# A change to a kernel

A Trainium2 kernel in raw Bass. Each change is traced through the code before it is run; then its result is given, and at the end why.

## The inputs

From the reference program:

~~~python
kernel_name = 'mk_audio_tower_d1_tok_aud1d512_r4_1fe26c'
~~~

The reference program's inputs, by name, type and shape:

~~~text
x: float32 [64, 5000]
L0_tok_weight: float32 [16, 5000, 128]
L0_tok_bias: float32 [16, 128]
L0_tok_mask: float32 [5000, 128]
L0_attn_gamma: float32 [128]
L0_attn_w_qkv: float32 [128, 1536]
L0_attn_b_qkv: float32 [1536]
L0_attn_w_a: float32 [128, 512]
L0_attn_b_a: float32 [512]
L0_attn_w_out: float32 [512, 128]
L0_attn_b_out: float32 [128]
L0_ffn_Ws: float32 [128, 8]
L0_ffn_bs: float32 [8]
L0_ffn_W1: float32 [8, 128, 512]
L0_ffn_b1: float32 [8, 512]
L0_ffn_W2: float32 [8, 512, 128]
L0_ffn_b2: float32 [8, 128]
~~~

## The kernel

This version passes the check below. Parts that the changes do not touch are left out, as marked.

~~~python
from contextlib import ExitStack
import concourse.bass as bass
from concourse import mybir
F32 = mybir.dt.float32
BF16 = mybir.dt.bfloat16
I32 = mybir.dt.int32
ALU = mybir.AluOpType
ACT = mybir.ActivationFunctionType
AX = mybir.AxisListType
P = 128
B = 64
E = 16
G = 5000
D = 128
HEADS = 8
DH = 64
INNER = HEADS * DH
HP = HEADS // 2
NX = 8
F = 512
FC = F // P
LN_EPS = 1e-5
NORM_FLOOR = 1e-12
SCALE = DH ** -0.5
A_FLOOR = 1e-10
INV_FLOOR = 1e-8
EH = E // 2
GT = G // P
GREM = G - GT * P
TC = 2
NCH = -(-(GT + 1) // TC)
SLOT = EH * TC * D
NSLOT = 5
UB = 16
NU = B // UB
NT = 2 * NU
NTOK = B * E
HTOK = NTOK // 2
TILES = NTOK // P + NX - 1
ROW = D + 4
NCONST = 14
NO_TOKEN = 4096.0
AHEAD = {"norm": 2, "gates": 3, "values": 2, "first": 2, "pair0": 2, "pair1": 2, "pair2": 2, "pair3": 1,
         "project": 2}
LEAD = 1
B1 = slice(0, F)
B2 = slice(F, F + D)
BV = slice(F + D, F + D + INNER)
BO = slice(F + D + INNER, F + D + INNER + D)
NBIAS = F + D + INNER + D
def build(nc, x_t, weight, tok_bias, mask, gamma, w_qkv, bq, bk, b_v, w_a, ba, w_out, b_out,
          w_s, b_s, w1, b1, w2, b2, out):
    ctx = ExitStack()
    with ctx:
        def sb(name, shape, dt=F32):
            return ctx.enter_context(nc.sbuf_tensor(name, shape, dt))
        def sem(name):
            return ctx.enter_context(nc.semaphore(name))
# ... lines 59 to 64 left out
        wqkv_sb = sb("wqkv_sb", [P, 3 * INNER])
# ... lines 66 to 68 left out
        bq_sb = sb("bq_sb", [P, HP])
# ... lines 70 to 77 left out
        sel0 = sb("sel0", [3 * NX, P], BF16)
        ones_bf = sb("ones_bf", [P, P], BF16)
        earlier = sb("earlier", [P, P], BF16)
        keep = sb("keep", [P, 2, P])
# ... lines 82 to 84 left out
        base = sb("base", [P, NX])
        steps = sb("steps", [P, NX])
        before = sb("before", [P, NX, NX])
# ... lines 88 to 102 left out
        xnT = sb("xnT", [P, HTOK])
        gl = sb("gl", [P, HP, HTOK])
        cum = sb("cum", [P, HP, HTOK])
        ginv = sb("ginv", [P, HP, HTOK])
        kraw = sb("kraw", [P, 2, HTOK])
        qraw = sb("qraw", [P, 2, HTOK])
        ks = sb("ks", [P, 2, HP, HTOK])
        qs = sb("qs", [P, 2, HTOK])
        vv = sb("vv", [P, 2, NU, INNER])
        att = sb("att", [P, 4, 2, HTOK])
        aoT = sb("aoT", [P, HP, HTOK])
# ... lines 114 to 127 left out
        first = sb("first", [P, NX])
# ... lines 129 to 137 left out
        bias_b = sb("bias_b", [3 * NX, NBIAS], BF16)
        pick = sb("pick", [3 * NX, TILES, P], BF16)
        srow = ks[:, :, :, :].rearrange("p a b c -> p (a b c)")[:, 0:TILES * ROW].rearrange("p (t r) -> p t r", r=ROW)
# ... lines 141 to 149 left out
        bank = [ctx.enter_context(nc.psum_tensor(f"bank{i}", [P, 512], F32)) for i in range(8)]
        h_rows = nc.dram_tensor("h_rows", [2, B, EH * D], F32, kind="Internal").ap()
        sorted_rows = nc.dram_tensor("sorted_rows", [TILES * P, ROW], F32, kind="Internal").ap()
# ... lines 153 to 170 left out
        const_pool = sem("const_pool")
# ... lines 172 to 183 left out
        gate_exp = sem("gate_exp")
# ... lines 185 to 190 left out
        v_ps = sem("v_ps")
        v_done = sem("v_done")
        k_ps = sem("k_ps")
        k_raw = sem("k_raw")
        q_raw = sem("q_raw")
        k_done = sem("k_done")
        q_ps = sem("q_ps")
        q_done = sem("q_done")
        sim_ps = sem("sim_ps")
        att_done = sem("att_done")
        ao_ps = sem("ao_ps")
        ao_done = sem("ao_done")
# ... lines 203 to 231 left out
        def rows_of(c):
            ts = (GT - 1, GT) if c == 0 else range(TC * (c - 1), TC * c)
            return [(t, P if t < GT else GREM) for t in ts]
        def slot_in_count(n):
            total = 0
            for m in range(n % NSLOT, n + 1, NSLOT):
                h, c = divmod(m, NCH)
                dmas = 2 if c == 0 else 1
                total += 16 * dmas * (2 if h == 0 else 1)
            return total
        def masked_count(n):
            return sum(3 if m % NCH == 0 else 2 for m in range(n + 1))
        def chunk_view(n):
            return ring[:, n % NSLOT, :].rearrange("p (e t d) -> p e t d", e=EH, t=TC)
# ... lines 246 to 251 left out
        class Ahead:
            def __init__(self):
                self.next = NCH
            def after(self, stage, half):
                n0 = self.next
                if half == 0:
                    count = AHEAD[stage] if stage != "route" else 2 * NCH - n0
                    self.next = min(2 * NCH, n0 + count)
                return range(n0, self.next)
        def sim_group(half, hp, key_half):
            return hp if half == 0 else HP + 2 * hp + key_half
        def group_reader(n):
            return n + 1 if n < HP else HP + (n - HP) // 2 + 1
        @block.sync
        def _(sp):
            def load_chunk(n):
                half, c = divmod(n, NCH)
                s = slot_in[n % NSLOT]
                if n >= NSLOT:
                    sp.wait_ge(used, n - NSLOT + 1)
                ts = [t for t, k in rows_of(c) if k == P]
                t0, t1 = ts[0], ts[-1] + 1
                v = chunk_view(n)
                if half == 0:
                    sp.dma_start(maskt[:, t0:t1, :], m_main[:, t0:t1, :]).then_inc(s, 16)
                sp.dma_start(v[:, :, 0:t1 - t0, :], w_main[:, half * EH:(half + 1) * EH, t0:t1, :]).then_inc(s, 16)
                if c == 0:
                    if half == 0:
                        sp.dma_start(maskt[0:GREM, GT, :], m_rest).then_inc(s, 16)
                    sp.dma_start(v[0:GREM, :, 1, :], w_rest[:, half * EH:(half + 1) * EH, :]).then_inc(s, 16)
            for n in range(2 * NCH):
                load_chunk(n)
                if n == 0:
                    sp.dma_start(xT[0:GREM, GT, :], x_rest).then_inc(x_in, 16)
                    sp.dma_start(xT[:, 0:GT, :], x_main).then_inc(x_in, 16)
                if n == NCH - 1:
                    sp.dma_start(wa_sb[:], w_a).then_inc(wa_in, 16)
                    sp.dma_start(wqkv_sb[:, 2 * INNER:3 * INNER], w_qkv[:, 2 * INNER:3 * INNER]).then_inc(wv_in, 16)
                if n == NCH:
                    sp.dma_start(wqkv_sb[:, 0:2 * INNER], w_qkv[:, 0:2 * INNER]).then_inc(wqk_in, 16)
                    sp.dma_start(wout_sb[:], w_out.rearrange("(c p) d -> p c d", p=P)).then_inc(wout_in, 16)
                if n == NCH + 8:
                    sp.wait_ge(const_pool, NCONST)
                    sp.dma_start(sorted_rows.rearrange("(t p) r -> p t r", p=P),
                                 zero_row[:].rearrange("p (a r) -> p a r", a=1).broadcast_to([P, TILES, ROW]))\
                        .then_inc(zeroed, 16)
            sp.wait_ge(used, 2 * NCH)
            sp.dma_start(w1_sb.rearrange("p (e f) -> p e f", e=NX), w1.rearrange("e d f -> d e f")).then_inc(w1_in, 16)
            sp.dma_start(w2_sb.rearrange("p (e f) -> p e f", e=NX),
                         w2.rearrange("e (p c) d -> p e (c d)", c=FC)).then_inc(w2_in, 16)
            sp.wait_ge(spread, 16 * NT)
            sp.wait_ge(ao_ps, 2 * HP)
            for j in range(TILES):
                if j >= 4:
                    sp.wait_ge(srow_in[j % 4], 16 * (j // 4))
                sp.dma_start(srow[:, j, :], sorted_rows[j * P:(j + 1) * P, :]).then_inc(srow_in[j % 4], 16)
        @block.gpsimd
        def _(pool):
            count = [0]
            def link(ins):
                count[0] += 1
                ins.then_inc(pool_step, 1)
                pool.wait_ge(pool_step, count[0])
            link(nc.gpsimd.memset(ident[:], 0.0))
            nc.gpsimd.affine_select(out=ident[:], in_=ident[:], compare_op=ALU.not_equal, fill=1.0, base=0,
                                    pattern=[[-1, P]], channel_multiplier=1).then_inc(const_pool, 1)
            nc.gpsimd.memset(ones_bf[:], 1.0).then_inc(const_pool, 1)
            nc.gpsimd.memset(pow_half[:], -0.5).then_inc(const_pool, 1)
            link(nc.gpsimd.memset(earlier[:], 1.0))
            nc.gpsimd.affine_select(out=earlier[:], in_=earlier[:], compare_op=ALU.is_gt, fill=0.0, base=0,
                                    pattern=[[1, P]], channel_multiplier=-1).then_inc(const_pool, 1)
            link(nc.gpsimd.memset(keep[:], SCALE))
            for s in range(2):
                v = keep[:, s, :].rearrange("p (b e) -> p b e", e=EH)
                link(nc.gpsimd.affine_select(out=v, in_=v, compare_op=ALU.is_ge, fill=0.0, base=0,
                                             pattern=[[-EH, UB], [0, EH]], channel_multiplier=1))
                link(nc.gpsimd.affine_select(out=v, in_=v, compare_op=ALU.is_ge, fill=0.0, base=EH - 1,
                                             pattern=[[EH, UB], [0, EH]], channel_multiplier=-1))
            nc.gpsimd.affine_select(out=keep[:, 0, :], in_=keep[:, 0, :], compare_op=ALU.is_ge, fill=0.0, base=0,
                                    pattern=[[1, P]], channel_multiplier=-1).then_inc(const_pool, 1)
            link(nc.gpsimd.memset(restart[:], 1.0))
            nc.gpsimd.memset(restart[:].rearrange("p (b e) -> p b e", e=EH)[:, :, 0:1], 0.0).then_inc(const_pool, 1)
            small = dict(allow_small_or_imprecise_dtypes=True)
            nc.gpsimd.iota(rev[:], [[-1, NX]], base=NX, channel_multiplier=0, **small).then_inc(const_pool, 1)
            nc.gpsimd.iota(steps[:], [[P, NX]], base=0, channel_multiplier=0, **small).then_inc(const_pool, 1)
            nc.gpsimd.iota(tile_no[:], [[1, TILES]], base=0, channel_multiplier=0, **small).then_inc(const_pool, 1)
            nc.gpsimd.iota(pidx[:], [[0, 1]], base=0, channel_multiplier=1).then_inc(const_pool, 1)
            link(nc.gpsimd.memset(before[:], 1.0))
            nc.gpsimd.affine_select(out=before[:], in_=before[:], compare_op=ALU.is_gt, fill=0.0, base=0,
                                    pattern=[[1, NX], [-1, NX]], channel_multiplier=0).then_inc(const_pool, 1)
            link(nc.gpsimd.memset(part[:], 1.0))
            link(nc.gpsimd.affine_select(out=part[:, 0:3], in_=part[:, 0:3], compare_op=ALU.is_ge, fill=0.0, base=0,
# ... lines 344 to 375 left out
        def _(act):
# ... lines 377 to 392 left out
            for half in range(2):
# ... lines 394 to 399 left out
                def gate(g):
                    act.wait_ge(gate_cum, 2 * half + g + 1)
                    nc.scalar.activation(gl[:, 2 * g:2 * g + 2, :], cum[:, 2 * g:2 * g + 2, :], ACT.Exp, scale=-1.0)\
                        .then_inc(gate_a, 1)
                    act.wait_ge(gate_cap, 2 * half + g + 1)
                    nc.scalar.activation(ginv[:, 2 * g:2 * g + 2, :], ginv[:, 2 * g:2 * g + 2, :], ACT.Exp)\
                        .then_inc(gate_inv, 1)
                def gate_log(g):
                    act.wait_ge(gate_clip, 2 * half + g + 1)
                    nc.scalar.activation(gl[:, 2 * g:2 * g + 2, :], gl[:, 2 * g:2 * g + 2, :], ACT.Ln)\
                        .then_inc(gate_ln, 1)
                def values(u):
                    act.wait_ge(v_ps, half * NU + u + 1)
                    nc.scalar.activation(vv[:, half, u, :], bank[2 + u % 2][:], ACT.Copy).then_inc(v_done, 1)
                def key_query(hp):
                    i = half * HP + hp
                    act.wait_ge(k_ps, i + 1)
                    if i >= 2:
                        act.wait_ge(k_done, i - 1)
                    nc.scalar.activation(kraw[:, i % 2, :], bank[2][:], ACT.Identity, bias=bk_sb[:, hp:hp + 1])\
                        .then_inc(k_raw, 1)
                    act.wait_ge(q_ps, i + 1)
                    if i >= 2:
                        act.wait_ge(q_done, i - 1)
                    nc.scalar.activation(qraw[:, i % 2, :], bank[3][:], ACT.Identity, bias=bq_sb[:, hp:hp + 1])\
                        .then_inc(q_raw, 1)
                for hp in range(HP):
                    act.wait_ge(gate_ps, half * HP + hp + 1)
# ... lines 428 to 431 left out
                    nc.scalar.activation(gl[:, hp, :], bank[4 + hp][:], ACT.Exp, scale=-1.0,
                                         bias=nba_sb[:, hp:hp + 1]).then_inc(gate_exp, 1)
                gate_log(0)
                gate_log(1)
# ... lines 436 to 443 left out
                for hp in range(HP):
                    if hp + 2 < HP:
                        key_query(hp + 2)
                    i = half * HP + hp
                    act.wait_ge(ao_ps, i + 1)
                    if half and hp == 0:
                        act.wait_ge(y_ps, half)
                    nc.scalar.activation(aoT[:, hp, :], bank[1][:], ACT.Copy).then_inc(ao_done, 1)
                act.wait_ge(h1T_ps, half + 1)
                nc.scalar.activation(h1T[:], bank[1][:], ACT.Copy).then_inc(h1T_done, 1)
                act.wait_ge(lm_done, half + 1)
                nc.scalar.activation(ex[:], lg[:], ACT.Exp).then_inc(ex_done, 1)
            def take_xT(j):
                act.wait_ge(sxT_ps, j + 1)
                if j >= 4:
                    act.wait_ge(hid_ps, j - 3)
                nc.scalar.activation(sxT[:, j % 4, :], bank[j % 2][:, 0:P], ACT.Copy).then_inc(sxT_done, 1)
            take_xT(0)
            take_xT(1)
# ... lines 463 to 470 left out
        def _(dve):
            count = [0]
            ahead = Ahead()
            def link(ins):
                count[0] += 1
                ins.then_inc(dve_step, 1)
                dve.wait_ge(dve_step, count[0])
            def mask_chunk(n):
                half, c = divmod(n, NCH)
                dve.wait_ge(slot_in[n % NSLOT], slot_in_count(n))
                v = chunk_view(n)
                ts = [t for t, k in rows_of(c) if k == P]
                t0, w = ts[0], len(ts)
                for s in range(2):
                    part_v = v[:, s * NU:(s + 1) * NU, 0:w, :]
                    m = maskt[:, t0:t0 + w, :].rearrange("p (a t) d -> p a t d", a=1).broadcast_to([P, NU, w, D])
                    nc.vector.tensor_tensor(part_v, part_v, m, ALU.mult).then_inc(masked, 1)
                if c == 0:
                    part_v = v[0:GREM, :, 1, :]
                    m = maskt[0:GREM, GT:GT + 1, :].broadcast_to([GREM, EH, D])
                    nc.vector.tensor_tensor(part_v, part_v, m, ALU.mult).then_inc(masked, 1)
# ... lines 492 to 547 left out
            for half in range(2):
                def after(stage):
                    for n in ahead.after(stage, half):
                        if n + LEAD < 2 * NCH:
                            mask_chunk(n + LEAD)
                dve.wait_ge(used, NCH * (half + 1))
                if half:
                    dve.wait_ge(h_out, 32)
# ... lines 556 to 563 left out
                for u in range(NU):
                    nc.vector.tensor_scalar(xn[:, u, :], hraw[:, u, :], mv[:, u, 0:1], scale[:, u:u + 1],
                                            ALU.subtract, ALU.mult).then_inc(xn_done, 1)
                if half == 0:
                    for n in range(NCH, NCH + LEAD):
                        mask_chunk(n)
                after("norm")
                for g in range(2):
                    gs = gl[:, 2 * g:2 * g + 2, :]
                    dve.wait_ge(gate_exp, half * HP + 2 * g + 2)
                    nc.vector.tensor_scalar(gs, gs, 1.0, 1.0 / A_FLOOR, ALU.add, ALU.min).then_inc(gate_clip, 1)
                after("gates")
                for g in range(2):
# ... lines 577 to 589 left out
                    if half:
                        dve.wait_ge(k_done, HP)
                    nc.vector.tensor_scalar_min(ginv[:, 2 * g:2 * g + 2, :], cs, 40.0).then_inc(gate_cap, 1)
                after("values")
                def scaled_key_query(hp):
                    i = half * HP + hp
                    dve.wait_ge(k_raw, i + 1)
                    dve.wait_ge(gate_inv, 2 * half + hp // 2 + 1)
                    nc.vector.scalar_tensor_tensor(ks[:, half, hp, :], ginv[:, hp, :], 1.0 / INV_FLOOR, kraw[:, i % 2, :],
                                                   ALU.min, ALU.mult).then_inc(k_done, 1)
                    dve.wait_ge(q_raw, i + 1)
                    if i >= 2:
                        dve.wait_ge(sim_ps, sim_group((i - 2) // HP, (i - 2) % HP, (i - 2) // HP) + 1)
                    nc.vector.tensor_tensor(qs[:, i % 2, :], qraw[:, i % 2, :], gl[:, hp, :], ALU.mult).then_inc(q_done, 1)
                def mask_scores(hp):
                    for key_half in range(half + 1):
                        n = sim_group(half, hp, key_half)
                        dve.wait_ge(sim_ps, n + 1)
                        if n >= 4:
                            dve.wait_ge(ao_ps, group_reader(n - 4))
                        m = keep[:, int(key_half < half), :].rearrange("p (a i) -> p a i", a=1).broadcast_to([P, NU, P])
                        for odd in range(2):
                            nc.vector.tensor_tensor(att[:, n % 4, odd, :].rearrange("p (u i) -> p u i", u=NU),
                                                    bank[4 + 2 * (n % 2) + odd][:].rearrange("p (u i) -> p u i", u=NU),
                                                    m, ALU.mult).then_inc(att_done, 1)
# ... lines 615 to 635 left out
                def over_x(ap):
                    return ap.rearrange("p (u a) -> p u a", a=1).broadcast_to([P, NU, NX])
                def over_u(ap):
                    return ap.rearrange("p (a x) -> p a x", a=1).broadcast_to([P, NU, NX])
# ... lines 640 to 655 left out
            def over_t(ap):
                return ap.rearrange("p (a x) -> p a x", a=1).broadcast_to([P, NT, NX])
# ... lines 658 to 680 left out
            def normalise(j):
                dve.wait_ge(srow_in[j % 4], 16 * (j // 4 + 1))
                if j >= 4:
                    dve.wait_ge(sxT_ps, j - 3)
                nc.vector.tensor_scalar(sx[:, j % 4, :], srow[:, j, 0:D], srow[:, j, D:D + 1], srow[:, j, D + 1:D + 2],
                                        ALU.subtract, ALU.mult).then_inc(sx_done, 1)
            dve.wait_ge(owner_done, 1)
            owner = [dve.value_load(owner_i[0:1, j:j + 1], min_val=0, max_val=NX - 1) for j in range(TILES)]
            def take_weights(j):
                if j == 0:
                    dve.wait_ge(w1_in, 16)
                    dve.wait_ge(w2_in, 16)
                if j >= 3:
                    dve.wait_ge(hid_ps, j - 2)
                    dve.wait_ge(ffn_ps, j - 2)
                nc.vector.tensor_copy(w1_now[j % 3], w1_sb[:, bass.ds(owner[j] * F, F)]).then_inc(w_now, 1)
                nc.vector.tensor_copy(w2_now[j % 3], w2_sb[:, bass.ds(owner[j] * F, F)]).then_inc(w_now, 1)
            def finish(j):
                dve.wait_ge(ffn_ps, j + 1)
                if j >= 4:
                    dve.wait_ge(stored[j % 4], 16 * (j // 4))
                nc.vector.scalar_tensor_tensor(fin[:, j % 4, :], bank[6 + j % 2][:, 0:D], srow[:, j, D + 2:D + 3],
                                               srow[:, j, 0:D], ALU.mult, ALU.add).then_inc(fin_done, 1)
            take_weights(0)
            take_weights(1)
            normalise(0)
            normalise(1)
            for j in range(TILES + 1):
                if j + 2 < TILES:
                    normalise(j + 2)
                    take_weights(j + 2)
                if j == 0:
                    for k in range(4):
                        dve.wait_ge(srow_in[k], 16 * len(range(k, TILES, 4)))
                    link(nc.vector.tensor_scalar_add(dest_f[:], srow[:, :, D + 3], NO_TOKEN))
                    nc.vector.tensor_copy(dest[:], dest_f[:]).then_inc(dest_done, 1)
                if j >= 1:
                    finish(j - 1)
        @block.tensor
        def _(pe):
            ahead = Ahead()
            def multiply_chunk(n):
                half, c = divmod(n, NCH)
                if n == NCH:
                    pe.wait_ge(raw_done, 1)
                pe.wait_ge(masked, masked_count(n))
                v = chunk_view(n)
                for i, (t, k) in enumerate(rows_of(c)):
                    for s in range(2):
                        mm = nc.tensor.matmul(bank[0][s * B:(s + 1) * B, :], xT[0:k, t, :],
                                              v[0:k, s * NU:(s + 1) * NU, i, :],
                                              start=(t == GT - 1), stop=(t == GT - 2), tile_position=(0, s * B))
                mm.then_inc(used, 1)
            pe.wait_ge(x_in, 32)
            for n in range(NCH):
# ... lines 736 to 743 left out
            for half in range(2):
                def after(stage):
                    for n in ahead.after(stage, half):
                        multiply_chunk(n)
# ... lines 748 to 755 left out
                if half:
                    pe.wait_ge(att_done, 2 * HP)
                pe.wait_ge(wa_in, 16)
                for hp in range(HP):
# ... lines 760 to 763 left out
                for u in range(NU):
                    i = half * NU + u
                    if u >= 2:
                        pe.wait_ge(v_done, i - 1)
                    elif half:
                        pe.wait_ge(h1_done if u == 0 else lm_done, half)
                    nc.tensor.matmul(bank[2 + u % 2][:], xnT[:, u * P:(u + 1) * P], wqkv_sb[:, 2 * INNER:3 * INNER],
                                     start=True, stop=False)
                    nc.tensor.matmul(bank[2 + u % 2][:], sel0[:], bias_b[:, BV], start=False, stop=True).then_inc(v_ps, 1)
                def keys_queries(hp):
                    i = half * HP + hp
                    if hp == 0:
                        pe.wait_ge(v_done, (half + 1) * NU)
                    else:
                        pe.wait_ge(k_raw, i)
                    nc.tensor.matmul(bank[2][:], wqkv_sb[:, INNER + hp * P:INNER + (hp + 1) * P], xnT[:],
                                     start=True, stop=True).then_inc(k_ps, 1)
                    if hp:
                        pe.wait_ge(q_raw, i)
                    nc.tensor.matmul(bank[3][:], wqkv_sb[:, hp * P:(hp + 1) * P], xnT[:],
                                     start=True, stop=True).then_inc(q_ps, 1)
                def scores(hp):
                    i = half * HP + hp
                    pe.wait_ge(k_done, i + 1)
                    pe.wait_ge(q_done, i + 1)
                    for key_half in range(half + 1):
                        n = sim_group(half, hp, key_half)
                        pe.wait_ge(gate_exp, HP * (half + 1))
                        if n >= 2:
                            pe.wait_ge(att_done, 2 * (n - 1))
                        for u in range(NU):
                            for odd in range(2):
                                r = slice(odd * DH, (odd + 1) * DH)
                                mm = nc.tensor.matmul(bank[4 + 2 * (n % 2) + odd][:, u * P:(u + 1) * P],
                                                      ks[r, key_half, hp, u * P:(u + 1) * P],
                                                      qs[r, i % 2, u * P:(u + 1) * P],
                                                      start=True, stop=True, tile_position=(odd * DH, 0))
                        mm.then_inc(sim_ps, 1)
                def mix(hp):
                    i = half * HP + hp
                    if hp == 0:
                        pe.wait_ge(xnT_done, half + 1)
                    else:
                        pe.wait_ge(ao_done, i)
                    pe.wait_ge(att_done, 2 * (sim_group(half, hp, half) + 1))
                    for u in range(NU):
                        for key_half in range(half + 1):
                            n = sim_group(half, hp, key_half)
                            for odd in range(2):
                                h = 2 * hp + odd
                                mm = nc.tensor.matmul(bank[1][odd * DH:(odd + 1) * DH, u * P:(u + 1) * P],
                                                      vv[:, key_half, u, h * DH:(h + 1) * DH],
                                                      att[:, n % 4, odd, u * P:(u + 1) * P],
                                                      start=(key_half == 0), stop=(key_half == half),
                                                      tile_position=(0, odd * DH))
                    mm.then_inc(ao_ps, 1)
                pe.wait_ge(wqk_in, 16)
                keys_queries(0)
                keys_queries(1)
# ... lines 823 to 825 left out
                for hp in range(HP):
                    if hp + 2 < HP:
                        keys_queries(hp + 2)
                    if hp + 1 < HP:
                        scores(hp + 1)
                    mix(hp)
                    after(f"pair{hp}")
                pe.wait_ge(wout_in, 16)
                pe.wait_ge(ao_done, HP * (half + 1))
                pe.wait_ge(k_raw, HP * (half + 1))
                nc.tensor.matmul(bank[2][:].rearrange("p (u d) -> p u d", u=NU), sel0[:],
                                 bias_b[:, BO].rearrange("p (a d) -> p a d", a=1).broadcast_to([3 * NX, NU, D]),
                                 start=True, stop=False)
                for u in range(NU):
                    for hp in range(HP):
                        mm = nc.tensor.matmul(bank[2][:, u * P:(u + 1) * P], aoT[:, hp, u * P:(u + 1) * P],
                                              wout_sb[:, hp, :], start=False, stop=(u == NU - 1 and hp == HP - 1))
                mm.then_inc(y_ps, 1)
                after("project")
                pe.wait_ge(h1_done, half + 1)
# ... lines 846 to 865 left out
            def transpose_rows(j):
                pe.wait_ge(sx_done, j + 1)
                if j >= 2:
                    pe.wait_ge(sxT_done, j - 1)
                nc.tensor.transpose(bank[j % 2][:, 0:P], sx[:, j % 4, :], ident[:]).then_inc(sxT_ps, 1)
            def expand(j):
                pe.wait_ge(sxT_done, j + 1)
                pe.wait_ge(w_now, 2 * j + 2)
                if j >= 2:
                    pe.wait_ge(hid_done, j - 1)
                w1v = w1_now[j % 3].rearrange("p (f c) -> p c f", c=FC)
                b1v = bias_b[:, B1].rearrange("p (f c) -> p c f", c=FC)
                for c in range(FC):
                    o = bank[2 + j % 2][:, c * P:(c + 1) * P]
                    nc.tensor.matmul(o, b1v[:, c, :], pick[:, j, :], start=True, stop=False)
                    mm = nc.tensor.matmul(o, w1v[:, c, :], sxT[:, j % 4, :], start=False, stop=True)
                mm.then_inc(hid_ps, 1)
            def contract(j):
                pe.wait_ge(hid_done, j + 1)
                if j >= 2:
                    pe.wait_ge(fin_done, j - 1)
                o = bank[6 + j % 2][:, 0:D]
                nc.tensor.matmul(o, pick[:, j, :], bias_b[:, B2], start=True, stop=False)
                for c in range(FC):
                    mm = nc.tensor.matmul(o, hid[:, j % 2, c * P:(c + 1) * P], w2_now[j % 3][:, c * D:(c + 1) * D],
                                          start=False, stop=(c == FC - 1))
                mm.then_inc(ffn_ps, 1)
            transpose_rows(0)
            transpose_rows(1)
            for j in range(TILES + 1):
                if j < TILES:
                    expand(j)
                if j + 2 < TILES:
                    transpose_rows(j + 2)
                if j >= 1:
                    contract(j - 1)
def kernel(x, L0_tok_weight, L0_tok_bias, L0_tok_mask, L0_attn_gamma, L0_attn_w_qkv, L0_attn_b_qkv, L0_attn_w_a,
           L0_attn_b_a, L0_attn_w_out, L0_attn_b_out, L0_ffn_Ws, L0_ffn_bs, L0_ffn_W1, L0_ffn_b1, L0_ffn_W2,
           L0_ffn_b2):
    import numpy as np
    import concourse.bacc as bacc
    from concourse.bass_utils import run_bass_kernel_spmd
    def by_partition(v):
        return np.ascontiguousarray(np.asarray(v).reshape(-1, P).T)
    bqkv = np.asarray(L0_attn_b_qkv)
    arrays = {
        "x_t": np.ascontiguousarray(np.asarray(x).T),
        "weight": np.asarray(L0_tok_weight),
        "tok_bias": np.asarray(L0_tok_bias),
        "mask": np.asarray(L0_tok_mask),
        "gamma": by_partition(L0_attn_gamma),
        "w_qkv": np.asarray(L0_attn_w_qkv),
        "bq": by_partition(bqkv[0:INNER]),
        "bk": by_partition(bqkv[INNER:2 * INNER]),
        "b_v": bqkv[2 * INNER:3 * INNER].reshape(1, INNER),
        "w_a": np.asarray(L0_attn_w_a),
        "ba": by_partition(L0_attn_b_a),
        "w_out": np.asarray(L0_attn_w_out),
        "b_out": np.asarray(L0_attn_b_out).reshape(1, D),
        "w_s": np.asarray(L0_ffn_Ws),
        "b_s": np.asarray(L0_ffn_bs).reshape(1, NX),
        "w1": np.asarray(L0_ffn_W1),
        "b1": np.asarray(L0_ffn_b1),
        "w2": np.asarray(L0_ffn_W2),
        "b2": np.asarray(L0_ffn_b2),
    }
    nc = bacc.Bacc("TRN2", target_bir_lowering=False, num_devices=1)
    feeds, aps = {}, {}
    for name, a in arrays.items():
        feeds[f"in_{name}"] = np.ascontiguousarray(a)
        aps[name] = nc.dram_tensor(f"in_{name}", a.shape, mybir.dt.from_np(a.dtype), kind="ExternalInput").ap()
    aps["out"] = nc.dram_tensor("out_tower", (B, E, D), F32, kind="ExternalOutput").ap()
    build(nc, **aps)
    r = run_bass_kernel_spmd(nc, [feeds], core_ids=[0])
    return r.results[0]["out_tower"]
~~~

## The check

Each version is built for the chip and then run in the instruction-level simulator with its race detector on. The run must end, and the outputs must be finite and agree with the reference within bounds. A version can fail by a data race, a semaphore race, a deadlock, NaN or inf, wrong values, a read of memory that it has not written, or a refusal by the build. The simulator fills memory that was never written with NaN and refuses most reads of bytes that still belong to an earlier tile.

## Change 1, to the kernel above

~~~diff
--- before.py
+++ after.py
@@ -32,17 +32,19 @@
 SLOT = EH * TC * D
 NSLOT = 5
 UB = 16
+GQ = P // 2
 NU = B // UB
 NT = 2 * NU
 NTOK = B * E
 HTOK = NTOK // 2
 TILES = NTOK // P + NX - 1
 ROW = D + 4
-NCONST = 14
+NCONST = 13
 NO_TOKEN = 4096.0
-AHEAD = {"norm": 2, "gates": 3, "values": 2, "first": 2, "pair0": 2, "pair1": 2, "pair2": 2, "pair3": 1,
-         "project": 2}
-LEAD = 1
+PE_AHEAD = {"norm": 2, "gates": 3, "values": 2, "first": 2, "pair0": 2, "pair1": 2, "pair2": 2, "pair3": 1,
+            "project": 2}
+DVE_AHEAD = {"start": 0, "norm": 3, "clip": 2, "scan": 2, "first": 2, "pair0": 2, "pair1": 2, "pair2": 2,
+             "pair3": 2, "project": 2}
 B1 = slice(0, F)
 B2 = slice(F, F + D)
 BV = slice(F + D, F + D + INNER)
@@ -78,7 +80,7 @@
         sel0 = sb("sel0", [3 * NX, P], BF16)
         ones_bf = sb("ones_bf", [P, P], BF16)
         earlier = sb("earlier", [P, P], BF16)
-        keep = sb("keep", [P, 2, P])
+        keep = sb("keep", [P, 3, GQ])
         restart = sb("restart", [P, 2 * HTOK], BF16)
         pow_half = sb("pow_half", [P, 4])
         rev = sb("rev", [P, NX])
@@ -106,10 +108,10 @@
         ginv = sb("ginv", [P, HP, HTOK])
         kraw = sb("kraw", [P, 2, HTOK])
         qraw = sb("qraw", [P, 2, HTOK])
-        ks = sb("ks", [P, 2, HP, HTOK])
+        ks = sb("ks", [P, HP, NU, 4, GQ])
         qs = sb("qs", [P, 2, HTOK])
-        vv = sb("vv", [P, 2, NU, INNER])
-        att = sb("att", [P, 4, 2, HTOK])
+        vv = sb("vv", [P, 2 * NU, INNER])
+        att = sb("att", [P, 3, 2, HTOK])
         aoT = sb("aoT", [P, HP, HTOK])
         rows = sb("rows", [P, NT, ROW])
         h1T = xnT
@@ -137,7 +139,7 @@
         bias_p = [b[0:3 * NX, 0:2, :].rearrange("p a b -> p (a b)").bitcast(BF16)[:, 0:NBIAS] for b in (gl, cum, ginv)]
         bias_b = sb("bias_b", [3 * NX, NBIAS], BF16)
         pick = sb("pick", [3 * NX, TILES, P], BF16)
-        srow = ks[:, :, :, :].rearrange("p a b c -> p (a b c)")[:, 0:TILES * ROW].rearrange("p (t r) -> p t r", r=ROW)
+        srow = ks[:, :, :, :, :].rearrange("p h u x q -> p (h u x q)")[:, 0:TILES * ROW].rearrange("p (t r) -> p t r", r=ROW)
         sx = gl[:, 0, :].rearrange("p (a b) -> p a b", a=4)
         sxT = gl[:, 1, :].rearrange("p (a b) -> p a b", a=4)
         hid = cum[:, 0:2, :]
@@ -250,18 +252,17 @@
         x_main = x_t[0:GT * P, :].rearrange("(p t) b -> p t b", t=GT)
         x_rest = x_t[GT * P:G, :]
         class Ahead:
-            def __init__(self):
+            def __init__(self, table):
+                self.table = table
                 self.next = NCH
             def after(self, stage, half):
                 n0 = self.next
                 if half == 0:
-                    count = AHEAD[stage] if stage != "route" else 2 * NCH - n0
+                    count = self.table[stage] if stage != "route" else 2 * NCH - n0
                     self.next = min(2 * NCH, n0 + count)
                 return range(n0, self.next)
-        def sim_group(half, hp, key_half):
-            return hp if half == 0 else HP + 2 * hp + key_half
-        def group_reader(n):
-            return n + 1 if n < HP else HP + (n - HP) // 2 + 1
+        def key_block(half, s):
+            return (0, 3)[s] if half == 0 else 1 + s
         @block.sync
         def _(sp):
             def load_chunk(n):
@@ -322,13 +323,16 @@
                                     pattern=[[1, P]], channel_multiplier=-1).then_inc(const_pool, 1)
             link(nc.gpsimd.memset(keep[:], SCALE))
             for s in range(2):
-                v = keep[:, s, :].rearrange("p (b e) -> p b e", e=EH)
+                r = slice(s * GQ, (s + 1) * GQ)
+                v = keep[r, :, :].rearrange("p m (b e) -> p m b e", e=EH)
                 link(nc.gpsimd.affine_select(out=v, in_=v, compare_op=ALU.is_ge, fill=0.0, base=0,
-                                             pattern=[[-EH, UB], [0, EH]], channel_multiplier=1))
+                                             pattern=[[0, 3], [-EH, GQ // EH], [0, EH]], channel_multiplier=1))
                 link(nc.gpsimd.affine_select(out=v, in_=v, compare_op=ALU.is_ge, fill=0.0, base=EH - 1,
-                                             pattern=[[EH, UB], [0, EH]], channel_multiplier=-1))
-            nc.gpsimd.affine_select(out=keep[:, 0, :], in_=keep[:, 0, :], compare_op=ALU.is_ge, fill=0.0, base=0,
-                                    pattern=[[1, P]], channel_multiplier=-1).then_inc(const_pool, 1)
+                                             pattern=[[0, 3], [EH, GQ // EH], [0, EH]], channel_multiplier=-1))
+                link(nc.gpsimd.affine_select(out=keep[r, 0, :], in_=keep[r, 0, :], compare_op=ALU.is_ge, fill=0.0,
+                                             base=0, pattern=[[1, GQ]], channel_multiplier=-1))
+                link(nc.gpsimd.affine_select(out=keep[r, 2 - s, :], in_=keep[r, 2 - s, :], compare_op=ALU.is_ge,
+                                             fill=0.0, base=0, pattern=[[1, GQ]], channel_multiplier=-1))
             link(nc.gpsimd.memset(restart[:], 1.0))
             nc.gpsimd.memset(restart[:].rearrange("p (b e) -> p b e", e=EH)[:, :, 0:1], 0.0).then_inc(const_pool, 1)
             small = dict(allow_small_or_imprecise_dtypes=True)
@@ -410,12 +414,14 @@
                         .then_inc(gate_ln, 1)
                 def values(u):
                     act.wait_ge(v_ps, half * NU + u + 1)
-                    nc.scalar.activation(vv[:, half, u, :], bank[2 + u % 2][:], ACT.Copy).then_inc(v_done, 1)
+                    for s in range(2):
+                        r = slice((s ^ half) * GQ, ((s ^ half) + 1) * GQ)
+                        nc.scalar.activation(vv[r, 2 * u + s, :], bank[2 + u % 2][r, :], ACT.Copy).then_inc(v_done, 1)
                 def key_query(hp):
                     i = half * HP + hp
                     act.wait_ge(k_ps, i + 1)
                     if i >= 2:
-                        act.wait_ge(k_done, i - 1)
+                        act.wait_ge(k_done, 2 * (i - 1))
                     nc.scalar.activation(kraw[:, i % 2, :], bank[2][:], ACT.Identity, bias=bk_sb[:, hp:hp + 1])\
                         .then_inc(k_raw, 1)
                     act.wait_ge(q_ps, i + 1)
@@ -470,7 +476,7 @@
         @block.vector
         def _(dve):
             count = [0]
-            ahead = Ahead()
+            ahead = Ahead(DVE_AHEAD)
             def link(ins):
                 count[0] += 1
                 ins.then_inc(dve_step, 1)
@@ -548,8 +554,8 @@
             for half in range(2):
                 def after(stage):
                     for n in ahead.after(stage, half):
-                        if n + LEAD < 2 * NCH:
-                            mask_chunk(n + LEAD)
+                        mask_chunk(n)
+                after("start")
                 dve.wait_ge(used, NCH * (half + 1))
                 if half:
                     dve.wait_ge(h_out, 32)
@@ -564,15 +570,12 @@
                 for u in range(NU):
                     nc.vector.tensor_scalar(xn[:, u, :], hraw[:, u, :], mv[:, u, 0:1], scale[:, u:u + 1],
                                             ALU.subtract, ALU.mult).then_inc(xn_done, 1)
-                if half == 0:
-                    for n in range(NCH, NCH + LEAD):
-                        mask_chunk(n)
                 after("norm")
                 for g in range(2):
                     gs = gl[:, 2 * g:2 * g + 2, :]
                     dve.wait_ge(gate_exp, half * HP + 2 * g + 2)
                     nc.vector.tensor_scalar(gs, gs, 1.0, 1.0 / A_FLOOR, ALU.add, ALU.min).then_inc(gate_clip, 1)
-                after("gates")
+                after("clip")
                 for g in range(2):
                     gs = gl[:, 2 * g:2 * g + 2, :]
                     cs = cum[:, 2 * g:2 * g + 2, :]
@@ -588,30 +591,36 @@
                         .then_inc(gate_cum, 1)
                     dve.wait_ge(gate_cum, 2 * half + g + 1)
                     if half:
-                        dve.wait_ge(k_done, HP)
+                        dve.wait_ge(k_done, 2 * HP)
                     nc.vector.tensor_scalar_min(ginv[:, 2 * g:2 * g + 2, :], cs, 40.0).then_inc(gate_cap, 1)
-                after("values")
+                after("scan")
                 def scaled_key_query(hp):
                     i = half * HP + hp
                     dve.wait_ge(k_raw, i + 1)
                     dve.wait_ge(gate_inv, 2 * half + hp // 2 + 1)
-                    nc.vector.scalar_tensor_tensor(ks[:, half, hp, :], ginv[:, hp, :], 1.0 / INV_FLOOR, kraw[:, i % 2, :],
-                                                   ALU.min, ALU.mult).then_inc(k_done, 1)
+                    for s in range(2):
+                        g = ginv[:, hp, :].rearrange("p (u s q) -> p u s q", s=2, q=GQ)[:, :, s, :]
+                        k = kraw[:, i % 2, :].rearrange("p (u s q) -> p u s q", s=2, q=GQ)[:, :, s, :]
+                        nc.vector.scalar_tensor_tensor(ks[:, hp, :, key_block(half, s), :], g, 1.0 / INV_FLOOR, k,
+                                                       ALU.min, ALU.mult).then_inc(k_done, 1)
                     dve.wait_ge(q_raw, i + 1)
                     if i >= 2:
-                        dve.wait_ge(sim_ps, sim_group((i - 2) // HP, (i - 2) % HP, (i - 2) // HP) + 1)
+                        dve.wait_ge(sim_ps, i - 1)
                     nc.vector.tensor_tensor(qs[:, i % 2, :], qraw[:, i % 2, :], gl[:, hp, :], ALU.mult).then_inc(q_done, 1)
                 def mask_scores(hp):
-                    for key_half in range(half + 1):
-                        n = sim_group(half, hp, key_half)
-                        dve.wait_ge(sim_ps, n + 1)
-                        if n >= 4:
-                            dve.wait_ge(ao_ps, group_reader(n - 4))
-                        m = keep[:, int(key_half < half), :].rearrange("p (a i) -> p a i", a=1).broadcast_to([P, NU, P])
-                        for odd in range(2):
-                            nc.vector.tensor_tensor(att[:, n % 4, odd, :].rearrange("p (u i) -> p u i", u=NU),
-                                                    bank[4 + 2 * (n % 2) + odd][:].rearrange("p (u i) -> p u i", u=NU),
-                                                    m, ALU.mult).then_inc(att_done, 1)
+                    i = half * HP + hp
+                    dve.wait_ge(sim_ps, i + 1)
+                    if i >= 3:
+                        dve.wait_ge(ao_ps, i - 2)
+                    if half:
+                        cols, m = slice(0, HTOK), keep[:, 1:3, :].rearrange("p (a s) i -> p a (s i)", a=1)
+                    else:
+                        cols, m = slice(0, HTOK // 2), keep[:, 0:1, :]
+                    w = m.shape[-1]
+                    for odd in range(2):
+                        nc.vector.tensor_tensor(att[:, i % 3, odd, cols].rearrange("p (u i) -> p u i", u=NU),
+                                                bank[4 + 2 * (i % 2) + odd][:, cols].rearrange("p (u i) -> p u i", u=NU),
+                                                m.broadcast_to([P, NU, w]), ALU.mult).then_inc(att_done, 1)
                 scaled_key_query(0)
                 scaled_key_query(1)
                 after("first")
@@ -705,20 +714,22 @@
             take_weights(1)
             normalise(0)
             normalise(1)
+            normalise(2)
             for j in range(TILES + 1):
+                if j + 3 < TILES:
+                    normalise(j + 3)
+                if j >= 1:
+                    finish(j - 1)
                 if j + 2 < TILES:
-                    normalise(j + 2)
                     take_weights(j + 2)
                 if j == 0:
                     for k in range(4):
                         dve.wait_ge(srow_in[k], 16 * len(range(k, TILES, 4)))
                     link(nc.vector.tensor_scalar_add(dest_f[:], srow[:, :, D + 3], NO_TOKEN))
                     nc.vector.tensor_copy(dest[:], dest_f[:]).then_inc(dest_done, 1)
-                if j >= 1:
-                    finish(j - 1)
         @block.tensor
         def _(pe):
-            ahead = Ahead()
+            ahead = Ahead(PE_AHEAD)
             def multiply_chunk(n):
                 half, c = divmod(n, NCH)
                 if n == NCH:
@@ -764,16 +775,21 @@
                 for u in range(NU):
                     i = half * NU + u
                     if u >= 2:
-                        pe.wait_ge(v_done, i - 1)
+                        pe.wait_ge(v_done, 2 * (i - 1))
                     elif half:
                         pe.wait_ge(h1_done if u == 0 else lm_done, half)
-                    nc.tensor.matmul(bank[2 + u % 2][:], xnT[:, u * P:(u + 1) * P], wqkv_sb[:, 2 * INNER:3 * INNER],
-                                     start=True, stop=False)
-                    nc.tensor.matmul(bank[2 + u % 2][:], sel0[:], bias_b[:, BV], start=False, stop=True).then_inc(v_ps, 1)
+                    for s in range(2):
+                        c = (s ^ half) * GQ
+                        o = bank[2 + u % 2][c:c + GQ, :]
+                        nc.tensor.matmul(o, sel0[:, 0:GQ], bias_b[:, BV], start=True, stop=False, tile_position=(0, c))
+                        mm = nc.tensor.matmul(o, xnT[:, u * P + s * GQ:u * P + (s + 1) * GQ],
+                                              wqkv_sb[:, 2 * INNER:3 * INNER], start=False, stop=True,
+                                              tile_position=(0, c))
+                    mm.then_inc(v_ps, 1)
                 def keys_queries(hp):
                     i = half * HP + hp
                     if hp == 0:
-                        pe.wait_ge(v_done, (half + 1) * NU)
+                        pe.wait_ge(v_done, (half + 1) * 2 * NU)
                     else:
                         pe.wait_ge(k_raw, i)
                     nc.tensor.matmul(bank[2][:], wqkv_sb[:, INNER + hp * P:INNER + (hp + 1) * P], xnT[:],
@@ -784,38 +800,44 @@
                                      start=True, stop=True).then_inc(q_ps, 1)
                 def scores(hp):
                     i = half * HP + hp
-                    pe.wait_ge(k_done, i + 1)
+                    pe.wait_ge(k_done, 2 * (i + 1))
                     pe.wait_ge(q_done, i + 1)
-                    for key_half in range(half + 1):
-                        n = sim_group(half, hp, key_half)
-                        pe.wait_ge(gate_exp, HP * (half + 1))
-                        if n >= 2:
-                            pe.wait_ge(att_done, 2 * (n - 1))
-                        for u in range(NU):
-                            for odd in range(2):
-                                r = slice(odd * DH, (odd + 1) * DH)
-                                mm = nc.tensor.matmul(bank[4 + 2 * (n % 2) + odd][:, u * P:(u + 1) * P],
-                                                      ks[r, key_half, hp, u * P:(u + 1) * P],
-                                                      qs[r, i % 2, u * P:(u + 1) * P],
-                                                      start=True, stop=True, tile_position=(odd * DH, 0))
-                        mm.then_inc(sim_ps, 1)
+                    pe.wait_ge(gate_exp, HP * (half + 1))
+                    if i >= 2:
+                        pe.wait_ge(att_done, 2 * (i - 1))
+                    for u in range(NU):
+                        for odd in range(2):
+                            r = slice(odd * DH, (odd + 1) * DH)
+                            o = bank[4 + 2 * (i % 2) + odd]
+                            for s in range(2):
+                                g = 2 * u + s
+                                query = qs[r, i % 2, g * GQ:(g + 1) * GQ]
+                                if half:
+                                    key = ks[r, hp, u, 2 * s:2 * s + 2, :].rearrange("p x q -> p (x q)")
+                                    mm = nc.tensor.matmul(o[:, g * GQ:(g + 1) * GQ], key, query, start=True, stop=True,
+                                                          tile_position=(odd * DH, 0))
+                                else:
+                                    mm = nc.tensor.matmul(o[s * GQ:(s + 1) * GQ, u * GQ:(u + 1) * GQ],
+                                                          ks[r, hp, u, key_block(0, s), :], query, start=True, stop=True,
+                                                          tile_position=(odd * DH, s * GQ))
+                    mm.then_inc(sim_ps, 1)
                 def mix(hp):
                     i = half * HP + hp
                     if hp == 0:
                         pe.wait_ge(xnT_done, half + 1)
                     else:
                         pe.wait_ge(ao_done, i)
-                    pe.wait_ge(att_done, 2 * (sim_group(half, hp, half) + 1))
-                    for u in range(NU):
-                        for key_half in range(half + 1):
-                            n = sim_group(half, hp, key_half)
-                            for odd in range(2):
-                                h = 2 * hp + odd
-                                mm = nc.tensor.matmul(bank[1][odd * DH:(odd + 1) * DH, u * P:(u + 1) * P],
-                                                      vv[:, key_half, u, h * DH:(h + 1) * DH],
-                                                      att[:, n % 4, odd, u * P:(u + 1) * P],
-                                                      start=(key_half == 0), stop=(key_half == half),
-                                                      tile_position=(0, odd * DH))
+                    pe.wait_ge(att_done, 2 * (i + 1))
+                    for g in range(2 * NU):
+                        u, s = divmod(g, 2)
+                        keys = slice(0, P) if half else slice(s * GQ, (s + 1) * GQ)
+                        c = g * GQ if half else u * GQ
+                        for odd in range(2):
+                            h = 2 * hp + odd
+                            mm = nc.tensor.matmul(bank[1][odd * DH:(odd + 1) * DH, g * GQ:(g + 1) * GQ],
+                                                  vv[keys, g, h * DH:(h + 1) * DH],
+                                                  att[keys, i % 3, odd, c:c + GQ], start=True, stop=True,
+                                                  tile_position=(keys.start, odd * DH))
                     mm.then_inc(ao_ps, 1)
                 pe.wait_ge(wqk_in, 16)
                 keys_queries(0)
@@ -895,10 +917,10 @@
             for j in range(TILES + 1):
                 if j < TILES:
                     expand(j)
+                if j >= 1:
+                    contract(j - 1)
                 if j + 2 < TILES:
                     transpose_rows(j + 2)
-                if j >= 1:
-                    contract(j - 1)
 def kernel(x, L0_tok_weight, L0_tok_bias, L0_tok_mask, L0_attn_gamma, L0_attn_w_qkv, L0_attn_b_qkv, L0_attn_w_a,
            L0_attn_b_a, L0_attn_w_out, L0_attn_b_out, L0_ffn_Ws, L0_ffn_bs, L0_ffn_W1, L0_ffn_b1, L0_ffn_W2,
            L0_ffn_b2):
~~~

### Trace

1. Hunks in order.
- Constants: `GQ = 64`, `NCONST` 14 to 13, `AHEAD`/`LEAD` split into `PE_AHEAD` and `DVE_AHEAD`.
- Buffers: `keep` [P,3,64], `ks` [P,4,4,4,64], `vv` [P,8,512], `att` three slots, `srow` flattened from the new `ks`.
- Helpers: `Ahead(table)`, `key_block`; `sim_group` and `group_reader` go.
- Pool: `keep` built by partition halves, its `const_pool` increment gone.
- ACT: `values` makes two half-partition copies, so `v_done` rises by 2 per u; the `k_done` wait doubles.
- DVE: stages renamed, `ks` written in two parts (`k_done` +2), `mask_scores` once per pair.
- DVE tail: `normalise` runs three ahead, `finish` precedes `take_weights`.
- PE: values, scores and mix use 64-wide tiles in banks 1 to 7; `contract` precedes `transpose_rows`.

2. Is `NCONST = 13` the true count? The printed increments are ident, ones_bf, pow_half, earlier, restart, rev, steps, tile_no, pidx, before: 10. With keep the old printed count was 11 of 14, so 3 lie in omitted lines and the new sum is 13. Is keep itself still published? Every write to it is inside `link`, which waits on `pool_step` before the later counted instructions are issued. A full `const_pool` of 13 therefore implies keep has landed.

3. Mask contents, taking the channel index as counted from the operand's first partition, which the local patterns assume (the Trainium skill does not say). Both halves keep p in [8b, 8b+7]. Rows 0-63 (s=0) are causal in m=0 and m=2; rows 64-127 (s=1) in m=0 and m=1. In half 1 a group with s=0 takes key blocks 0,1: block 0 is half-0 s=0 (rows 0-63, full), block 1 is half-1 s=0 (rows 64-127, causal). That is m=1. With s=1, blocks 2,3 are half-1 s=1 (rows 0-63, causal) and half-0 s=1 (full): m=2. The masks match.

4. Does `vv` use the same row order? Half 0 writes rows `s*64`, half 1 rows `(s^1)*64` at index 2u+s. For s=0 half-1 values sit in rows 64-127; for s=1 in rows 0-63. This agrees with step 3. The halves write disjoint bytes, so half 1 has no reader to wait for. Mix in half 0 reads only `keys = s*64..`, already written.

5. Values semaphores. u=2, half 0: i=2, `v_done >= 2`, both copies of u=0. u=3: 4. Half 1, u=2: i=6, wait 10 = five groups, i=0..4. Last, `keys_queries(0)` waits 8 and then 16. In PSUM the two column tiles own different quadrants, so one `start=True` does not clear the other; each bias matmul begins its group and the K=128 matmul adds.

6. `ks` and `k_done`. i=0 raises it to 2, i=7 to 16. `scores` waits 2(i+1); the kraw reuse wait 2(i-1) at i=2 is 2, so both parts of i=0 have read. Before the half-1 ginv rewrite, `k_done >= 2*HP` = 8 covers all half-0 readers. Source and output views are [P,4,64]. Half 1 writes blocks 1 and 2, disjoint from 0 and 3. The alias needs 15*132 = 1980 of 4096 elements, and its loader waits for `ao_ps` 8, which follows all scores.

7. Scores and `sim_ps`. It now rises once per i. The qs write at i=2 waits 1, group 0. Score banks alternate: i=2 waits `att_done >= 2`, i=7 waits 12, group 5. Half 0 writes `o[s*64.., u*64..]`, filling columns 0-255 on all 128 partitions, exactly what DVE reads. The two row tiles selected by odd go to different banks. Half 1 fills 8*64 = 512 columns. The half-1 gate matmuls overwrite banks 4 to 7 only after `att_done >= 8`, all four half-0 groups.

8. `att` with three slots: i=3 waits `ao_ps >= 1` (mix 0), i=7 waits 5 (mix 4, slot 1). PE issues scores(hp+1) then mix(hp), so DVE at i never needs a mix later than i-3: no cycle. Half 0 writes columns 0-255 and mix reads `c = u*GQ`, at most 192+64. No unwritten bytes are read. The broadcasts give [P,4,64] and [P,4,128].

9. Mix in half 0 uses tile positions (0 or 64, odd*64), all into `bank[1]`. Can two row tiles meet in one bank and quadrant? Yes: g=0, odd=0 uses row 0 and g=1, odd=0 uses row 64; both write partitions 0-63 of bank 1, columns 0-63 and 64-127. The Trainium skill's PSUM page lists this as a hazard on silicon (different row tiles of one bank need software synchronisation). The bytes are disjoint and each matmul is start and stop, so no partial sum is lost. The same page states that matmuls start and complete in program order, so `ao_ps` on the last one covers all for the ACT reader. Whether the check's race detector models the row-tile collision within one engine is not shown. This stays open as a risk.

10. Lookahead, chunks 20 to 39. DVE totals reach 22, 24, 26, 28, 30, 32, 34, 36, 38; PE totals reach 21, 24, 26, 28, 30, 32, 34, 35, 37. DVE covers PE at each stage. Does a load starve DVE? Chunk 24 needs `used` 20 (half 0 complete); 26 needs 22 (PE norm); 28 needs 24 (gates); 30 needs 26 (values); 36 needs 32 (pair1); 38 needs 34 (pair2). Each is available one stage back. Route takes 39 on DVE and 38, 39 on PE. In half 1 the ranges are empty. The omitted stage calls cannot be checked for position, but the only clear reductions from the old lead leave DVE level with PE.

11. Tail. DVE trip j: `normalise(j+3)` needs `sxT_ps >= j`; transpose j-1 is issued in PE trip j-3. Slot (j+3)%4 equals (j-1)%4, so that reader is the right one. `finish(j-1)` needs contract(j-1) in PE trip j, which needs expand(j) first and so weights j, copied in DVE trip j-2. `take_weights(j+2)` waits hid_ps and ffn_ps j, the slot's last reader. At j=0 `take_weights(2)` waits on nothing and `dest` is still formed before finish(0). At the end j=15 only finish(14) and contract(14) run.

12. Does moving `contract` before `transpose_rows(j+2)` close a loop? contract(j-1) needs `hid_done >= j`, from hidden(j-1), which needs expand(j-1), earlier. An ACT order of take_xT(j+2) before hidden(j) still resolves, since hidden(j-1) lies in the previous trip. The ACT loop itself is left out, so no more is claimed.

13. Weighing: counts, masks, layouts and lookahead all agree. The riskiest new access is mix's half-0 pair of row tiles in `bank[1]`; for values it is closed by disjoint columns and in-order matmul completion before `mm.then_inc(ao_ps, 1)`, while the silicon hazard would count as a bank conflict if the checker models it. The forecast is that the version passes, with a data race as the main alternative.

Verdict before the run: it passes the check (chance of passing: 68 in 100).

### Result

The version failed with a data race.

~~~text
PsumBankConflict: PSUM bank conflict (core 0): PE WRITE(bank1) and the earlier PE WRITE(bank1) both use PSUM bank 1, partitions 0-31, and nothing orders them: the earlier instruction is PE instruction #180 and engine PE is only synchronized with PE instructions through #153. PSUM collision: two Tensor Engine matmuls from different row tiles (stationary operands at SBUF partitions 0 and 64, tiling mode 64x64) write the same PSUM bank quadrant (partitions 0-63 and 0-63) without ordering. The PE array runs different row tiles of one tiling mode concurrently; on trn2 this is NRT error 1004 (PSUM_COLLISION) at 4 or more fp32 columns per matmul and silently wrong sums at 1-2 columns.
Prior Instruction I-1735 :  PE Matmult wait:S[att_done]>=2 out=[dt.float32@bank1_set:[[512, 64], [1, 64]]] in=[dt.float32@att_set:[[3072, 64], [1, 64]], dt.float32@vv_set:[[4096, 64], [1, 64]]] start_tensor_calc=True stop_tensor_calc=True tile_size=(64, 64) tile_position=(0, 0) 
Current Instruction I-1737 :  PE Matmult out=[dt.float32@bank1_set+64:[[512, 64], [1, 64]]] in=[dt.float32@att_set+196608:[[3072, 64], [1, 64]], dt.float32@vv_set+262656:[[4096, 64], [1, 64]]] start_tensor_calc=True stop_tensor_calc=True tile_size=(64, 64) tile_position=(64, 0) 
~~~

## Trying a fix

Step 9 found it. Instruction I-1735 is g=0, row tile 0; I-1737 is g=1, row tile 64. Both write partitions 0-63 of bank1 unordered. Completed row-tile-0 matmuls must precede any row-tile-64 matmul; disjoint columns do not suffice. Scores give each row tile its own bank.

~~~diff
--- before.py
+++ after.py
@@ -203,4 +203,5 @@
         ao_ps = sem("ao_ps")
         ao_done = sem("ao_done")
+        low_rows = sem("low_rows")
         y_ps = sem("y_ps")
         h1_done = sem("h1_done")
@@ -829,6 +830,10 @@
                         pe.wait_ge(ao_done, i)
                     pe.wait_ge(att_done, 2 * (i + 1))
-                    for g in range(2 * NU):
-                        u, s = divmod(g, 2)
+                    for n in range(2 * NU):
+                        s, u = divmod(n, NU)
+                        g = 2 * u + s
+                        if n == NU and not half:
+                            mm.then_inc(low_rows, 1)
+                            pe.wait_ge(low_rows, hp + 1)
                         keys = slice(0, P) if half else slice(s * GQ, (s + 1) * GQ)
                         c = g * GQ if half else u * GQ
~~~

Half 0 now issues all eight s=0 matmuls, waits for the last one's completion, then issues the eight s=1 matmuls. `low_rows` reaches hp + 1 per pair, and `ao_done` already separates successive pairs in bank 1. Half 1 uses full-height row tiles and needs no wait. The added self-wait depends only on earlier matmuls, so it cannot close a cycle. The remaining risk is a later fault in half 1 or the tail that the stopped run hid. Chance of passing: 85 in 100.

The patched version passed the check.

The run confirms that the `low_rows` wait closes the conflict and that nothing later fails; the patched version was not run on a chip. The patch cures the fault. It gives up the overlap of the two row tiles in half 0 of `mix`. "must precede any row-tile-64 matmul" is too wide: only tiles that share a bank and quadrant need ordering, and either may go first.

## Why change 1 failed

The deciding rule is on the PSUM page of the Trainium skill: different row tiles of one tiling mode must not write one bank and quadrant unsynchronised.

In the earlier kernel `mix` used all 128 key rows with `tile_position=(0, odd * DH)`, so it had only one row tile in `bank[1]`.

A chip would be harmed: the page gives an error for outputs of this width (this kernel on a chip: not run).

The trace in hindsight. Step 9 found the hazard and cited it, then left it "open as a risk". Step 13 set it aside through disjoint columns and "in-order matmul completion before `mm.then_inc(ao_ps, 1)`".

Program order makes the last increment safe for the ACT reader. It does not keep two row tiles from running at once: the TensorE page gives starts about 4 ns apart. The PSUM page reports error 1004 at four or more columns, so "no partial sum is lost" was no defence; each output here has 64.

Step 9 also said that the checker's treatment was not shown. That was true, since the check's list of failures does not name a PSUM bank conflict, but it was no ground for forecasting a pass against a hazard that the skill page states. The loop over g, with `keys.start` alternating 0 and 64 and no wait inside, was printed in full.

Recounted, the figures in steps 2, 5, 8 and 10 hold. The patched version passed, so the check showed no second fault.

To carry over. When a matmul is split into row tiles (here with operands at partitions 0 and 64), list the PSUM bank and partitions each tile writes. Two row tiles of one tiling mode in one bank and quadrant with no synchronisation between them are a fault even with disjoint columns and in-order completion.
